# A change to a kernel

A Trainium2 kernel in raw Bass for eight cores. Each change is traced through the code before it is run; then its result is given, and at the end why.

## The inputs

From the reference program:

~~~python
kernel_name = 'mk_cond_seq_d2_seqx_r2_253ef5'
~~~

The reference program's inputs, by name, type and shape, before any split over the cores:

~~~text
x: float32 [4, 1024, 512]
itok_B_34_63: int32 [4]
fside_Bx16xSxS_0: float32 [4, 16, 1024, 1024]
condB_theta: float32 [4]
condB_phi: float32 [4]
mask_Bx1xSxS_bk0: bool [4, 1, 1024, 1024]
L0_cond_W_ada: float32 [512, 1024]
L0_cond_b_ada: float32 [1024]
L0_cond_Wq: float32 [512, 512]
L0_cond_bq: float32 [512]
L0_cond_Wk: float32 [512, 512]
L0_cond_bk: float32 [512]
L0_cond_Wv: float32 [512, 512]
L0_cond_bv: float32 [512]
L0_cond_Wo: float32 [512, 512]
L0_cond_bo: float32 [512]
L0_cond_W1: float32 [512, 2048]
L0_cond_b1: float32 [2048]
L0_cond_W2: float32 [2048, 512]
L0_cond_b2: float32 [512]
L0_cond_g2: float32 [512]
L0_cond_beta2: float32 [512]
~~~

## The kernel

This version passes the check below. Parts that the changes do not touch are left out, as marked.

~~~python
import math
import numpy as np
import concourse.bass as bass
from concourse import mybir
from concourse.alu_op_type import AluOpType as ALU
ACT = mybir.ActivationFunctionType
F32 = mybir.dt.float32
F32R = mybir.dt.float32r
BF16 = mybir.dt.bfloat16
U8 = mybir.dt.uint8
I32 = mybir.dt.int32
CORES = 8
P = 128
B, S, D, H, F = 4, 1024, 512, 16, 2048
SHARE = CORES // B
OWN = S // SHARE
CH = 512
NC = S // CH
DH = D // H
KT = D // P
FT = F // P
GH = P // DH
NG = H // GH
NT = OWN // P
NK = S // P
UNITS = NG * NT
STEPS = UNITS * GH
HALVES = 2 * UNITS
HALF = D // 2
TERMS = 3
RING = 13
PROJ = 1 + NC
PROJ_MM = TERMS * KT
EPS = 1e-5
MASKED = -1e30
RESCALE = 4000.0
TWO_PI = 2.0 * math.pi
SIN_MAX = 3.1415925
ROUND = 1.5 * 2.0 ** 23
GELU = 1.702
LAG = 2
NU = 4
WRING = 4
ADA_W = DH
WARM_X, WARM_PROJ = 43, 10
KB = 1024
PARAMS = (("freq", HALF // P), ("turns", 2), ("b_ada", 2 * KT), ("bq", NG), ("bk", NG), ("b1", FT), ("g2", KT), ("beta2", KT))
SPLIT = ((0, 0), (0, 1), (1, 0))
def wait_if(eng, sem, value):
    if value > 0:
        eng.wait_ge(sem, value)
# ... lines 52 to 63 left out
def build_program(nc, io):
    mem = Memory(nc)
    new, put = mem.new, mem.put
    ident = new("ident", [P, P])
    identr = new("identr", [P, P], F32R)
    small = {n: new(n, s, d) for n, s, d in (
# ... lines 70 to 73 left out
        ("stats", [P, NK, 6], F32), ("mom", [P, NK, 2], F32), ("rstd", [P, NK], F32), ("nmr", [P, NK], F32),
        ("stats2", [P, NT, 6], F32), ("mom2", [P, NT, 2], F32), ("rstd2", [P, NT], F32),
        ("negmax", [P, STEPS], F32), ("half_max", [P, GH], F32), ("rowsum", [P, 2, GH], F32), ("rinv", [P, 2, GH], F32),
        ("eps", [P, 1], F32), ("rb", [P, P], F32), ("rbT", [P, P], F32), ("cn", [P, 2, P], F32),
        ("silu", [P, KT, ADA_W], F32), ("ada_row", [P, 2 * P], F32))}
    tok_i, tim, quo, rem, quo_hi, ang, turn_, trig = (small[n] for n in (
        "tok_i", "tim", "quo", "rem", "quo_hi", "ang", "turn", "trig"))
    scale1, shift, bqs, b1s, nsin, stats, mom, rstd, nmr = (small[n] for n in (
        "scale1", "shift", "bqs", "b1s", "nsin", "stats", "mom", "rstd", "nmr"))
    stats2, mom2, rstd2, silu, ada_row = (small[n] for n in ("stats2", "mom2", "rstd2", "silu", "ada_row"))
    eps, negmax, half_max, rowsum, rinv, rb, rbT, cn = (small[n] for n in (
        "eps", "negmax", "half_max", "rowsum", "rinv", "rb", "rbT", "cn"))
    params, at = {}, 0
    for n, width in PARAMS:
        params[n] = small["params"][:, at:at + width]
        at += width
    freq, turns, bada, bq, bk, b1, g2, beta2 = (params[n] for n, _ in PARAMS)
# ... lines 91 to 98 left out
    wqk = [put(at_wqk + p * 4 * KB, f"wqk{p}", [P, 2, KT, P], F32R) for p in range(2)]
    wqk_raw = put(at_wraw, "wqk_raw", [P, 2, KT, P])
# ... lines 101 to 103 left out
    maskneg = put(at_mask, "maskneg", [P, NT, S], BF16)
    ctx = [put(at_c + p * 8 * KB, f"ctx{p}", [P, NG, OWN], F32R) for p in range(2)]
# ... lines 106 to 109 left out
    mask8 = put(at_q + 4 * KB, "mask8", [P, NT, S], U8)
# ... lines 111 to 114 left out
    bo, b2 = (put(at_wraw + i * 2 * KB, n, [P, D]) for i, n in enumerate(("bo", "b2")))
    x2 = put(at_mask, "x2", [P, NT, D])
    hn = put(at_stage, "hn", [P, D])
    hfull = put(at_stage + 2 * KB, "hfull", [P, KT, P])
    hT = [put(at_probT + p * 8 * KB, f"hT{p}", [P, KT, OWN], F32R) for p in range(2)]
    w_raw = [put(at_x[1] + r * 4 * KB, f"w_raw{r}", [P, 2, D]) for r in range(WRING)]
    w_part = [[put(a + p * 4 * KB, f"w_part{r}_{p}", [P, 2, D], F32R) for p in range(2)]
              for r, a in enumerate((at_k[1], at_q, at_probT + 16 * KB, at_probT + 24 * KB))]
# ... lines 123 to 126 left out
    ps_s = [nc.alloc_psum_tensor(f"ps_s{j}", [P, CH], F32) for j in range(GH)]
    ps_pT = [nc.alloc_psum_tensor(f"ps_pT{r}", [P, CH], F32) for r in range(2)]
    ps_x, ps_ctx = (nc.alloc_psum_tensor(n, [P, CH], F32) for n in ("ps_x", "ps_ctx"))
    ps_o = [ps_x, ps_x, ps_pT[0], ps_x]
    ps_u = [ps_pT[1], ps_ctx, ps_pT[0], ps_x]
    sem = nc.alloc_semaphore
    cond_loaded, bv_loaded, wv_loaded, mask_loaded = (sem(n) for n in ("cond_loaded", "bv_loaded", "wv_loaded", "mask_loaded"))
# ... lines 134 to 145 left out
    wv_hi, wv_lo, v_mm, v_done = (sem(n) for n in ("wv_hi", "wv_lo", "v_mm", "v_done"))
    wq_hi, wk_hi, wq_lo, wk_lo = (sem(n) for n in ("wq_hi", "wk_hi", "wq_lo", "wk_lo"))
    proj_mm, proj_hi, proj_lo = (sem(n) for n in ("proj_mm", "proj_hi", "proj_lo"))
    mask_done, mask_added, qk_done, half_done, max_done, exp_done = (sem(n) for n in (
        "mask_done", "mask_added", "qk_done", "half_done", "max_done", "exp_done"))
    pT_ready = sem("pT_ready")
    pT_out = [sem(f"pT_out{h}") for h in range(2)]
    sum_checked = sem("sum_checked")
    rinv_done, rb_done, rb_turned, rbT_out, pv_done, cn_done, c_hi, c_lo = (sem(n) for n in (
        "rinv_done", "rb_done", "rb_turned", "rbT_out", "pv_done", "cn_done", "c_hi", "c_lo"))
    wo_hi, wo_lo, o_mm, x2_done, ln2_step, mom2_done, std2_done, hn_done = (sem(n) for n in (
        "wo_hi", "wo_lo", "o_mm", "x2_done", "ln2_step", "mom2_done", "std2_done", "hn_done"))
    hT_ready, h_aff, h_hi, h_lo = (sem(n) for n in ("hT_ready", "h_aff", "h_hi", "h_lo"))
    w_hi, w_lo, u_mm, sig_done, u_done, u_hi, u_lo = (sem(n) for n in ("w_hi", "w_lo", "u_mm", "sig_done", "u_done", "u_hi", "u_lo"))
    b1s_done, nsin_done, x2b_done, y_mm, y_done, cos_done, rot_done, out_done = (sem(n) for n in (
        "b1s_done", "nsin_done", "x2b_done", "y_mm", "y_done", "cos_done", "rot_done", "out_done"))
    SC = 1.0 / math.sqrt(DH)
    EARLY = [("proj", 0), ("proj", 1), ("v", 0), ("v", 1), ("v", 2), ("v", 3), ("proj", 2)]
    TURN_AT = 4
    V_AT = {0: (4, 5), 1: (6, 7)}
    early_bank = {("proj", 0): ps_x, ("proj", 1): ps_ctx, ("v", 0): ps_x, ("v", 1): ps_ctx, ("v", 2): ps_x,
                  ("v", 3): ps_ctx, ("proj", 2): ps_x, ("v", 4): ps_ctx, ("v", 5): ps_x, ("v", 6): ps_ctx, ("v", 7): ps_x}
    PROJ_AT = {2: (3, 0, 12), 3: (4, 0, 12), 4: (5, 0, 6), 5: (5, 6, 12)}
    for a, first in ((2, 7), (3, 15)):
        for i, (start, n) in enumerate(((first, 2), (first + 2, 3), (first + 5, 3))):
            for k in range(n):
                PROJ_AT[start + k] = (PROJ * a + i, k * PROJ_MM // n, (k + 1) * PROJ_MM // n)
    WQ_AT, WK_AT = {4: 2, 12: 3}, {6: 2, 15: 3}
    WO_AT, WO_PIECES = 24, 6
    FIRST_O = UNITS - NT
    def on_act(s, half):
        return half == 0 or s % GH == 1
    def wo_piece(x, i):
        lo, hi = (i * KT * D // WO_PIECES // 2 * 2, (i + 1) * KT * D // WO_PIECES // 2 * 2)
        return x[:].rearrange("p k n -> p (k n)")[:, lo:hi]
    def part_of(n, p):
        a, i = divmod(n, PROJ)
        return qp[a % 2][p][:] if i == 0 else kp[a % 2][p][:, (i - 1) * CH:i * CH]
    def bias_of(n):
        a, i = divmod(n, PROJ)
        return bqs[:, a:a + 1] if i == 0 else bk[:, a:a + 1]
    def proj_bank(n):
        return early_bank[("proj", n)][:] if n < PROJ else ps_x[:]
    def turned_unit(g):
        w = g // 2 - 1
        return w if 0 <= w < UNITS else None
    def weighted_unit(g):
        w = g // 2 - 2
        return w if 0 <= w < UNITS else None
    def finished_unit(g):
        w = g // 2 - 3
        return w if g % 2 == 0 and 0 <= w < UNITS else None
    AHEAD = WRING - LAG + 1
    ROTATE_AT = range(4, 4 + 2 * NT, 2)
    EARLY_U, EARLY_T = 2, 2
    block = nc.Block()
    with block:
        @block.sync
        def _(sp):
            def load_x(i):
                c, r = divmod(i, NK // 4)
                sp.dma_start(xin[c][:, 2 * r:2 * r + 2, :], io["x"][:, 2 * i:2 * i + 2, :]).then_inc(x_loaded[i], 16)
# ... lines 208 to 224 left out
                else:
                    sp.wait_ge(wo_lo, WO_PIECES)
                sp.dma_start(w_raw[r][:], io["W12"][f]).then_inc(w_loaded[r], 16)
            load_x(0)
            load_x(1)
            for kt in range(KT):
                sp.dma_start(ada[:, kt], io["W_ada"][kt * P:(kt + 1) * P, :]).then_inc(ada_loaded[kt], 16)
# ... lines 232 to 242 left out
            for g in range(HALVES):
# ... lines 244 to 247 left out
                            load_bias(s + RING)
                if g in (2, 8):
                    load_wqk(2 if g == 2 else 3)
                if g == WO_AT - 1:
                    sp.wait_ge(proj_mm, NG * PROJ)
                    sp.dma_start(wo_raw[:], io["Wo"]).then_inc(wo_loaded, 16)
                    sp.wait_ge(wk_lo, NG)
# ... lines 255 to 265 left out
        def _(pool):
# ... lines 267 to 269 left out
                               pattern=[[-1, P]], channel_multiplier=1).then_inc(ident_step, 1)
            pool.wait_ge(ident_step, 2)
            pool.tensor_copy(identr[:], ident[:]).then_inc(ident_step, 1)
            def turn_mask(t):
                pool.wait_ge(mask_loaded, 16)
                pool.tensor_scalar(maskneg[:, t, :], mask8[:, t, :], MASKED, None, ALU.mult).then_inc(mask_done, 1)
            def low_wk(a):
                pool.wait_ge(wk_hi, a + 1)
                pool.tensor_tensor(wqk[1][:, 1], wqk_raw[:, 1], wqk[0][:, 1].bitcast(F32), ALU.subtract).then_inc(wk_lo, 1)
            def low_context(w):
                pool.wait_ge(c_hi, w + 1)
                a, t = divmod(w, NT)
                cols = slice(t * P, (t + 1) * P)
                pool.tensor_tensor(ctx[1][:, a, cols], cn[:, w % 2, :], ctx[0][:, a, cols].bitcast(F32), ALU.subtract).then_inc(c_lo, 1)
            def low_w(f):
                r = f % WRING
                pool.wait_ge(w_hi, f + 1)
                pool.tensor_tensor(w_part[r][1][:], w_raw[r][:], w_part[r][0][:].bitcast(F32), ALU.subtract).then_inc(w_lo, 1)
            for kt in range(KT):
                pool.wait_ge(wv_hi, kt + 1)
                pool.tensor_tensor(wv[1][:, kt], wv_raw[:, kt], wv[0][:, kt].bitcast(F32), ALU.subtract).then_inc(wv_lo, 1)
            turn_mask(0)
            for s in range(STEPS):
                un, j = divmod(s, GH)
                if j == 0 and 0 < un < NT:
                    turn_mask(un)
                if j == 0 and un < NT:
                    pool.wait_ge(mask_done, un + 1)
                pool.wait_ge(bias_loaded[s % RING], 16 * (s // RING + 1))
                pool.tensor_tensor(row[s % RING][:], row[s % RING][:], maskneg[:, un % NT, :], ALU.add).then_inc(mask_added, 1)
                if s == GH - 1:
                    low_wk(1)
                    pool.tensor_scalar(b1s[:], b1, GELU, None, ALU.mult).then_inc(b1s_done, 1)
                    pool.tensor_scalar(nsin[:], trig[:, 0, 2:4], -1.0, None, ALU.mult).then_inc(nsin_done, 1)
                for g, a in WK_AT.items():
                    if s == 2 * g + 4:
                        low_wk(a)
                if j == 1 and un >= 4:
                    low_context(un - 4)
            for w in (UNITS - 4, UNITS - 3):
                low_context(w)
            low_w(0)
            low_w(1)
            low_context(UNITS - 2)
            low_context(UNITS - 1)
            low_w(2)
            low_w(3)
            for t in range(NT):
                pool.wait_ge(hn_done, t + 1)
                pool.wait_ge(rows_loaded, 16 * 2)
                pool.tensor_tensor(x2[:, t, :], x2[:, t, :], b2[:], ALU.add).then_inc(x2b_done, 1)
            for f in range(WRING, FT):
                low_w(f)
        @block.tensor
        def _(pe):
            def project(n, lo, hi):
# ... lines 326 to 376 left out
                        tr = pe.transpose(ps_pT[half][:, m * P:(m + 1) * P], row[s % RING][:, kt * P:(kt + 1) * P], ident[:])
                    tr.then_inc(pT_ready, 1)
            def turn_rb(w):
                pe.wait_ge(rb_done, w + 1)
                if w == 0:
                    pe.wait_ge(v_done, NK)
                wait_if(pe, cn_done, w)
                pe.transpose(ps_ctx[:, P:2 * P], rb[:], ident[:]).then_inc(rb_turned, 1)
            def context(w, tiles):
                a = w // NT
                if 0 in tiles:
                    pe.wait_ge(pT_out[0], GH * (w + 1))
                    pe.wait_ge(rbT_out, w + 1)
                    pe.wait_ge(v_done, NK)
                if NK // 2 in tiles:
                    pe.wait_ge(pT_out[1], GH * (w + 1))
                for kt in tiles:
                    for j in range(GH):
# ... lines 395 to 458 left out
            for g in range(HALVES + 2):
# ... lines 460 to 466 left out
                    else:
                        pe.wait_ge(v_done, {4: 4, 6: 5, 7: 6}[i])
                    values_of(i)
                if w1 is not None:
                    turn(GH * w1 + 2 * half)
                if half == 0 and w2 is not None:
                    turn_rb(w2)
                if g in PROJ_AT:
                    n, lo, hi = PROJ_AT[g]
                    if lo == 0:
                        if n == PROJ:
                            pe.wait_ge(v_done, NK)
                        pe.wait_ge(proj_lo, n)
                    project(n, lo, hi)
                if g == 2 * FIRST_O + 7:
                    output(0)
                if g == HALVES + 1:
                    output(1)
                if w1 is not None:
                    turn(GH * w1 + 2 * half + 1)
                if w2 is not None:
                    context(w2, range(half * NK // 2, (half + 1) * NK // 2))
            def hidden(f, lo, hi):
                r, cols = f % WRING, slice(lo * P, hi * P)
                if lo == 0:
# ... lines 492 to 508 left out
                mm.then_inc(y_mm, 1)
            turn_h(0)
            turn_rb(UNITS - 1)
            context(UNITS - 1, range(NK))
            output(2)
            turn_h(1)
            output(3)
            turn_h(2)
            for f in range(len(ps_u)):
                if f == EARLY_U:
                    turn_h(NT - 1)
                hidden(f, 0, EARLY_T)
            for f in range(FT + LAG):
                if f < len(ps_u):
                    hidden(f, EARLY_T, NT)
# ... lines 524 to 531 left out
        def copy_out(eng, do, s, half):
            un, j = divmod(s, GH)
            eng.wait_ge(pT_ready, 2 * s + half + 1)
            wait_if(eng, pv_done, un - 1)
            do(probT[un % 2][:, j, half * (NK // 2):(half + 1) * (NK // 2), :],
               ps_pT[half][:].rearrange("p (m q) -> p m q", q=P)).then_inc(pT_out[half], 1)
        @block.vector
        def _(dve):
# ... lines 540 to 603 left out
            def low_wq(a):
                dve.wait_ge(wq_hi, a + 1)
                dve.scalar_tensor_tensor(out=wqk[1][:, 0].rearrange("p k n -> p (k n)"), in0=wqk_raw[:, 0].rearrange("p k n -> p (k n)"), scalar=SC,
                                         in1=wqk[0][:, 0].rearrange("p k n -> p (k n)").bitcast(F32),
                                         op0=ALU.mult, op1=ALU.subtract).then_inc(wq_lo, 1)
            def low_proj(n):
                dve.wait_ge(proj_hi, n + 1)
                dve.scalar_tensor_tensor(out=part_of(n, 1), in0=proj_bank(n), scalar=bias_of(n), in1=part_of(n, 0).bitcast(F32),
                                         op0=ALU.add, op1=ALU.subtract).then_inc(proj_lo, 1)
            def add_bv(i):
                dve.wait_ge(v_mm, i + 1)
                if i == 0:
                    dve.wait_ge(bv_loaded, 16)
                dve.tensor_tensor(vst[:, i, :], early_bank[("v", i)][:], bv[:], ALU.add).then_inc(v_done, 1)
# ... lines 618 to 641 left out
            low_wq(0)
            for kt in range(KT):
                parts_own(kt)
            dve.wait_ge(wk_hi, 1)
            dve.tensor_tensor(wqk[1][:, 1], wqk_raw[:, 1], wqk[0][:, 1].bitcast(F32), ALU.subtract).then_inc(wk_lo, 1)
            stats_x(2)
            low_proj(0)
            stats_x(3)
# ... lines 650 to 658 left out
            add_bv(3)
            low_proj(2)
            low_wq(1)
            def softmax_in(g, j):
                un, half = divmod(g, 2)
                s = GH * un + j
                keys = slice(half * CH, (half + 1) * CH)
# ... lines 666 to 673 left out
                                             ALU.min, negmax[:, s:s + 1]).then_inc(max_done, 1)
            def inverse(w):
                dve.wait_ge(exp_done, GH * (w + 1))
                wait_if(dve, rb_turned, w)
                dve.scalar_tensor_tensor(out=rowsum[:, w % 2, :], in0=negmax[:, GH * w:GH * (w + 1)], scalar=-0.1 * MASKED,
                                         in1=rowsum[:, w % 2, :], op0=ALU.is_lt, op1=ALU.mult).then_inc(sum_checked, 1)
                dve.wait_ge(sum_checked, w + 1)
                dve.reciprocal(rinv[:, w % 2, :], rowsum[:, w % 2, :]).then_inc(rinv_done, 1)
            def finish_context(w):
                dve.wait_ge(pv_done, w + 1)
                wait_if(dve, c_lo, w - 1)
                dve.tensor_tensor(cn[:, w % 2, :], ps_ctx[:, 0:P], rbT[:], ALU.mult).then_inc(cn_done, 1)
            def out_of(s, half):
                if not on_act(s, half):
                    copy_out(dve, dve.tensor_copy, s, half)
            lns2 = [0]
            def ln2_link(ins):
                lns2[0] += 1
                ins.then_inc(ln2_step, 1)
                dve.wait_ge(ln2_step, lns2[0])
            def residual(t):
                dve.wait_ge(o_mm, t + 1)
                dve.wait_ge(rows_loaded, 16 * 2)
                dve.wait_ge(mask_added, STEPS)
                dve.tensor_tensor(x2[:, t, :], ps_o[t][:], bo[:], ALU.add).then_inc(x2_done, 1)
                dve.wait_ge(x2_done, t + 1)
                ln2_link(dve.bn_stats(stats2[:, t, :], x2[:, t, :]))
                dve.bn_aggr(mom2[:, t, :], stats2[:, t, :]).then_inc(mom2_done, 1)
            def normalise_h(t):
                dve.wait_ge(std2_done, t + 1)
                ln2_link(dve.reciprocal(rstd2[:, t:t + 1], rstd2[:, t:t + 1]))
                wait_if(dve, hT_ready, t)
                dve.tensor_scalar(hn[:], x2[:, t, :], mom2[:, t, 0:1], rstd2[:, t:t + 1], ALU.subtract, ALU.mult).then_inc(hn_done, 1)
            def low_h(t):
                dve.wait_ge(h_hi, t + 1)
                cols = slice(t * P, (t + 1) * P)
                dve.tensor_tensor(hT[1][:, :, cols], hfull[:], hT[0][:, :, cols].bitcast(F32), ALU.subtract).then_inc(h_lo, 1)
            def low_wo(i):
                dve.wait_ge(wo_hi, i + 1)
                dve.tensor_tensor(wo_piece(wo[1], i), wo_piece(wo_raw, i), wo_piece(wo[0], i).bitcast(F32), ALU.subtract).then_inc(wo_lo, 1)
            for g in range(HALVES):
                w1, w3 = turned_unit(g), finished_unit(g)
                half = g % 2
                if g == 1:
                    add_bv(5)
                if g == 2:
                    add_bv(7)
                if w3 is not None:
                    finish_context(w3)
                softmax_in(g, 0)
                softmax_in(g, 1)
                if w1 is not None:
# ... lines 726 to 729 left out
                softmax_in(g, 3)
                if g < 2:
                    add_bv(4 + 2 * g)
                if g in PROJ_AT and PROJ_AT[g][2] == PROJ_MM:
                    low_proj(PROJ_AT[g][0])
                if w1 is not None:
                    out_of(GH * w1 + 2 * half + 1, 1)
                if g in WQ_AT:
                    low_wq(WQ_AT[g])
                if 0 <= g - WO_AT < WO_PIECES:
                    low_wo(g - WO_AT)
            finish_context(UNITS - 3)
            residual(0)
            out_of(STEPS - 4, 1)
            normalise_h(0)
            out_of(STEPS - 2, 1)
            inverse(UNITS - 1)
            out_of(STEPS - 1, 1)
            residual(1)
            finish_context(UNITS - 2)
            low_h(0)
            normalise_h(1)
            finish_context(UNITS - 1)
            residual(2)
            low_h(1)
            normalise_h(2)
            residual(3)
            low_h(2)
            normalise_h(3)
            low_h(3)
            def add_sine(t, yv, ov, m, e):
                sn = (trig[:, 0, 2 + m:3 + m], nsin[:, m:m + 1])[e]
                return dve.scalar_tensor_tensor(out=ov[:, :, m, e], in0=yv[:, :, m, 1 - e], scalar=sn,
# ... lines 763 to 777 left out
                                         op0=ALU.add, op1=ALU.mult).then_inc(u_done, 1)
                dve.wait_ge(u_hi, f + 1)
                dve.tensor_tensor(u[f % NU][1][:], uf[f % 2][:], u[f % NU][0][:].bitcast(F32), ALU.subtract).then_inc(u_lo, 1)
            def finish(t):
                dve.wait_ge(rot_done, t + 1)
                dve.wait_ge(y_mm, NT * (FT - 2) + 2 * (t + 1))
                yv = ps_s[t][:].rearrange("p (g m e) -> p g m e", m=2, e=2)
# ... lines 785 to 794 left out
                finish(t)
        @block.scalar
        def _(act):
            act.dma_start(tok_i[:], io["tok"]).then_inc(cond_loaded, 16)
            act.dma_start(small["params"][:], io["params"]).then_inc(cond_loaded, 16)
            def root_x(i):
                act.wait_ge(mom_done, i + 1)
                act.activation(rstd[:, 2 * i:2 * i + 2], mom[:, 2 * i:2 * i + 2, 1], ACT.Sqrt, bias=eps[:, 0:1]).then_inc(std_done, 1)
            def high_wq(a):
                act.wait_ge(wqk_loaded, 16 * (a + 1))
                wait_if(act, proj_mm, PROJ * (a - 1) + 1 if a else 0)
                act.activation(wqk[0][:, 0], wqk_raw[:, 0], ACT.Copy, scale=SC).then_inc(wq_hi, 1)
# ... lines 807 to 810 left out
            def high_proj(n):
                act.wait_ge(proj_mm, n + 1)
                if n == 0:
                    act.wait_ge(bqs_done, 1)
                if n == PROJ:
                    act.wait_ge(mask_done, NT)
                if n == PROJ + 1:
                    act.wait_ge(wv_lo, KT)
                act.activation(part_of(n, 0), proj_bank(n), ACT.Identity, bias=bias_of(n)).then_inc(proj_hi, 1)
            def normal_x(m):
                act.wait_ge(nmr_done, m - NK // 2 + 1)
                act.activation(xin[1][:, m - NK // 2, :], xin[1][:, m - NK // 2, :], ACT.Identity,
                               scale=rstd[:, m:m + 1], bias=nmr[:, m:m + 1]).then_inc(xn_other, 1)
# ... lines 824 to 852 left out
            high_proj(1)
            for m in range(NK // 2, NK):
                normal_x(m)
            for kt in range(KT):
                parts_other(kt)
            high_proj(2)
            high_wq(1)
            high_wk(1)
            def exponential(s):
                un, j = divmod(s, GH)
# ... lines 863 to 867 left out
            def out_of(s):
                for half in range(2):
                    if on_act(s, half):
                        copy_out(act, act.copy, s, half)
            def broadcast_rb(w):
                act.wait_ge(rinv_done, w + 1)
                wait_if(act, rb_turned, w)
                act.copy(rb[:].rearrange("p (j d) -> p j d", j=GH), rinv[:, w % 2, :].unsqueeze(2).to_broadcast([P, GH, DH])).then_inc(rb_done, 1)
            def rb_out(w):
                act.wait_ge(rb_turned, w + 1)
                wait_if(act, cn_done, w)
                act.copy(rbT[:], ps_ctx[:, P:2 * P]).then_inc(rbT_out, 1)
            def high_context(w):
                a, t = divmod(w, NT)
                act.wait_ge(cn_done, w + 1)
                if w == 0:
                    act.wait_ge(v_mm, NK)
                act.copy(ctx[0][:, a, t * P:(t + 1) * P], cn[:, w % 2, :]).then_inc(c_hi, 1)
            def high_wo(i):
                act.wait_ge(wo_loaded, 16)
                act.wait_ge(qk_done, 2 * (UNITS - NT))
                act.wait_ge(proj_mm, NG * PROJ)
                act.copy(wo_piece(wo[0], i), wo_piece(wo_raw, i)).then_inc(wo_hi, 1)
# ... lines 891 to 900 left out
            def root_h(t):
                act.wait_ge(mom2_done, t + 1)
                act.activation(rstd2[:, t:t + 1], mom2[:, t, 1:2], ACT.Sqrt, bias=eps[:, 0:1]).then_inc(std2_done, 1)
# ... lines 904 to 908 left out
                                         scale=g2[:, kt:kt + 1], bias=beta2[:, kt:kt + 1])
                aff.then_inc(h_aff, 1)
            def high_h(t):
                act.wait_ge(h_aff, t + 1)
                if t == 0:
                    act.wait_ge(pv_done, UNITS - 1)
                act.copy(hT[0][:, :, t * P:(t + 1) * P], hfull[:]).then_inc(h_hi, 1)
            for g in range(HALVES):
                half = g % 2
                projected = PROJ_AT[g][0] if g in PROJ_AT and PROJ_AT[g][2] == PROJ_MM else None
                w0, w1, w2, w3 = g // 2, turned_unit(g), weighted_unit(g), finished_unit(g)
                if half == 0 and w1 is not None:
                    exponential(GH * w1 + 2)
                    out_of(GH * w1)
                    if w2 is not None:
                        rb_out(w2)
                    exponential(GH * w1 + 3)
                    if projected is not None:
                        high_proj(projected)
                    out_of(GH * w1 + 1)
                    if w3 is not None:
                        high_context(w3)
                if half == 1:
                    if w1 is not None:
                        out_of(GH * w1 + 2)
                    exponential(GH * w0)
                    exponential(GH * w0 + 1)
                    if projected is not None:
                        high_proj(projected)
                    if w1 is not None:
                        out_of(GH * w1 + 3)
                        broadcast_rb(w1)
                if g in WQ_AT:
                    high_wq(WQ_AT[g])
                if g in WK_AT:
                    high_wk(WK_AT[g])
                if 0 <= g - WO_AT < WO_PIECES:
                    high_wo(g - WO_AT)
            exponential(STEPS - 2)
            out_of(STEPS - 4)
            rb_out(UNITS - 2)
            exponential(STEPS - 1)
            out_of(STEPS - 3)
            high_context(UNITS - 3)
            out_of(STEPS - 2)
            root_h(0)
            split_w(0)
            out_of(STEPS - 1)
            broadcast_rb(UNITS - 1)
            high_context(UNITS - 2)
            rb_out(UNITS - 1)
            root_h(1)
            affine_h(0)
            high_h(0)
            split_w(1)
            high_context(UNITS - 1)
            affine_h(1)
            high_h(1)
            root_h(2)
            split_w(2)
            affine_h(2)
            high_h(2)
            root_h(3)
            split_w(3)
            affine_h(3)
            high_h(3)
            act.wait_ge(b1s_done, 1)
            def cosines(t):
                act.wait_ge(x2b_done, t + 1)
                act.wait_ge(pv_done, UNITS)
# ... lines 979 to 994 left out
def kernel(**inputs):
# ... lines 996 to 1024 left out
    io = {n: nc.dram_tensor(f"in_{n}", a.shape, mybir.dt.from_np(a.dtype), kind="ExternalInput").ap() for n, a in arrays[0].items()}
    io["out"] = nc.dram_tensor("out", [OWN, D], F32, kind="ExternalOutput").ap()
# ... lines 1027 to 1034 left out
~~~

## The check

Each version is built for the chip and then run in the instruction-level simulator with its race detector on. The run must end, and the outputs must be finite and agree with the reference within bounds. A version can fail by a data race, a semaphore race, a deadlock, NaN or inf, wrong values, a read of memory that it has not written, or a refusal by the build. The simulator fills memory that was never written with NaN and refuses most reads of bytes that still belong to an earlier tile.

## Change 1, to the kernel above

~~~diff
--- before.py
+++ after.py
@@ -41,6 +41,7 @@
 LAG = 2
 NU = 4
 WRING = 4
+NCN = 4
 ADA_W = DH
 WARM_X, WARM_PROJ = 43, 10
 KB = 1024
@@ -74,15 +75,15 @@
         ("stats", [P, NK, 6], F32), ("mom", [P, NK, 2], F32), ("rstd", [P, NK], F32), ("nmr", [P, NK], F32),
         ("stats2", [P, NT, 6], F32), ("mom2", [P, NT, 2], F32), ("rstd2", [P, NT], F32),
         ("negmax", [P, STEPS], F32), ("half_max", [P, GH], F32), ("rowsum", [P, 2, GH], F32), ("rinv", [P, 2, GH], F32),
-        ("eps", [P, 1], F32), ("rb", [P, P], F32), ("rbT", [P, P], F32), ("cn", [P, 2, P], F32),
+        ("eps", [P, 1], F32), ("poison", [P, NT], F32), ("rbT", [P, P], F32), ("cn", [P, NCN, P], F32),
         ("silu", [P, KT, ADA_W], F32), ("ada_row", [P, 2 * P], F32))}
     tok_i, tim, quo, rem, quo_hi, ang, turn_, trig = (small[n] for n in (
         "tok_i", "tim", "quo", "rem", "quo_hi", "ang", "turn", "trig"))
     scale1, shift, bqs, b1s, nsin, stats, mom, rstd, nmr = (small[n] for n in (
         "scale1", "shift", "bqs", "b1s", "nsin", "stats", "mom", "rstd", "nmr"))
     stats2, mom2, rstd2, silu, ada_row = (small[n] for n in ("stats2", "mom2", "rstd2", "silu", "ada_row"))
-    eps, negmax, half_max, rowsum, rinv, rb, rbT, cn = (small[n] for n in (
-        "eps", "negmax", "half_max", "rowsum", "rinv", "rb", "rbT", "cn"))
+    eps, negmax, half_max, rowsum, rinv, poison, rbT, cn = (small[n] for n in (
+        "eps", "negmax", "half_max", "rowsum", "rinv", "poison", "rbT", "cn"))
     params, at = {}, 0
     for n, width in PARAMS:
         params[n] = small["params"][:, at:at + width]
@@ -150,12 +151,11 @@
         "mask_done", "mask_added", "qk_done", "half_done", "max_done", "exp_done"))
     pT_ready = sem("pT_ready")
     pT_out = [sem(f"pT_out{h}") for h in range(2)]
-    sum_checked = sem("sum_checked")
-    rinv_done, rb_done, rb_turned, rbT_out, pv_done, cn_done, c_hi, c_lo = (sem(n) for n in (
-        "rinv_done", "rb_done", "rb_turned", "rbT_out", "pv_done", "cn_done", "c_hi", "c_lo"))
+    rinv_done, rb_turned, rbT_out, pv_done, cn_done, c_hi, c_lo, poison_done = (sem(n) for n in (
+        "rinv_done", "rb_turned", "rbT_out", "pv_done", "cn_done", "c_hi", "c_lo", "poison_done"))
     wo_hi, wo_lo, o_mm, x2_done, ln2_step, mom2_done, std2_done, hn_done = (sem(n) for n in (
         "wo_hi", "wo_lo", "o_mm", "x2_done", "ln2_step", "mom2_done", "std2_done", "hn_done"))
-    hT_ready, h_aff, h_hi, h_lo = (sem(n) for n in ("hT_ready", "h_aff", "h_hi", "h_lo"))
+    hT_ready, h_aff, h_late, h_hi, h_lo = (sem(n) for n in ("hT_ready", "h_aff", "h_late", "h_hi", "h_lo"))
     w_hi, w_lo, u_mm, sig_done, u_done, u_hi, u_lo = (sem(n) for n in ("w_hi", "w_lo", "u_mm", "sig_done", "u_done", "u_hi", "u_lo"))
     b1s_done, nsin_done, x2b_done, y_mm, y_done, cos_done, rot_done, out_done = (sem(n) for n in (
         "b1s_done", "nsin_done", "x2b_done", "y_mm", "y_done", "cos_done", "rot_done", "out_done"))
@@ -165,14 +165,15 @@
     V_AT = {0: (4, 5), 1: (6, 7)}
     early_bank = {("proj", 0): ps_x, ("proj", 1): ps_ctx, ("v", 0): ps_x, ("v", 1): ps_ctx, ("v", 2): ps_x,
                   ("v", 3): ps_ctx, ("proj", 2): ps_x, ("v", 4): ps_ctx, ("v", 5): ps_x, ("v", 6): ps_ctx, ("v", 7): ps_x}
-    PROJ_AT = {2: (3, 0, 12), 3: (4, 0, 12), 4: (5, 0, 6), 5: (5, 6, 12)}
+    PROJ_AT = {2: (3, 0, 12), 3: (4, 0, 6), 4: (4, 6, 12), 5: (5, 0, 6), 6: (5, 6, 12)}
     for a, first in ((2, 7), (3, 15)):
         for i, (start, n) in enumerate(((first, 2), (first + 2, 3), (first + 5, 3))):
             for k in range(n):
                 PROJ_AT[start + k] = (PROJ * a + i, k * PROJ_MM // n, (k + 1) * PROJ_MM // n)
     WQ_AT, WK_AT = {4: 2, 12: 3}, {6: 2, 15: 3}
-    WO_AT, WO_PIECES = 24, 6
+    WO_AT, WO_PIECES = 25, 5
     FIRST_O = UNITS - NT
+    OUTPUT_AT = {2 * FIRST_O + 6: 0, 2 * FIRST_O + 8: 1}
     def on_act(s, half):
         return half == 0 or s % GH == 1
     def wo_piece(x, i):
@@ -193,11 +194,12 @@
         w = g // 2 - 2
         return w if 0 <= w < UNITS else None
     def finished_unit(g):
-        w = g // 2 - 3
-        return w if g % 2 == 0 and 0 <= w < UNITS else None
+        w = (g - 5) // 2
+        return w if g % 2 == 1 and 0 <= w < UNITS else None
+    C_LAG = 6
     AHEAD = WRING - LAG + 1
     ROTATE_AT = range(4, 4 + 2 * NT, 2)
-    EARLY_U, EARLY_T = 2, 2
+    EARLY_T = 2
     block = nc.Block()
     with block:
         @block.sync
@@ -225,6 +227,8 @@
                 else:
                     sp.wait_ge(wo_lo, WO_PIECES)
                 sp.dma_start(w_raw[r][:], io["W12"][f]).then_inc(w_loaded[r], 16)
+            sp.dma_start(tok_i[:], io["tok"]).then_inc(cond_loaded, 16)
+            sp.dma_start(small["params"][:], io["params"]).then_inc(cond_loaded, 16)
             load_x(0)
             load_x(1)
             for kt in range(KT):
@@ -248,7 +252,7 @@
                             load_bias(s + RING)
                 if g in (2, 8):
                     load_wqk(2 if g == 2 else 3)
-                if g == WO_AT - 1:
+                if g == 23:
                     sp.wait_ge(proj_mm, NG * PROJ)
                     sp.dma_start(wo_raw[:], io["Wo"]).then_inc(wo_loaded, 16)
                     sp.wait_ge(wk_lo, NG)
@@ -270,9 +274,6 @@
                                pattern=[[-1, P]], channel_multiplier=1).then_inc(ident_step, 1)
             pool.wait_ge(ident_step, 2)
             pool.tensor_copy(identr[:], ident[:]).then_inc(ident_step, 1)
-            def turn_mask(t):
-                pool.wait_ge(mask_loaded, 16)
-                pool.tensor_scalar(maskneg[:, t, :], mask8[:, t, :], MASKED, None, ALU.mult).then_inc(mask_done, 1)
             def low_wk(a):
                 pool.wait_ge(wk_hi, a + 1)
                 pool.tensor_tensor(wqk[1][:, 1], wqk_raw[:, 1], wqk[0][:, 1].bitcast(F32), ALU.subtract).then_inc(wk_lo, 1)
@@ -280,7 +281,7 @@
                 pool.wait_ge(c_hi, w + 1)
                 a, t = divmod(w, NT)
                 cols = slice(t * P, (t + 1) * P)
-                pool.tensor_tensor(ctx[1][:, a, cols], cn[:, w % 2, :], ctx[0][:, a, cols].bitcast(F32), ALU.subtract).then_inc(c_lo, 1)
+                pool.tensor_tensor(ctx[1][:, a, cols], cn[:, w % NCN, :], ctx[0][:, a, cols].bitcast(F32), ALU.subtract).then_inc(c_lo, 1)
             def low_w(f):
                 r = f % WRING
                 pool.wait_ge(w_hi, f + 1)
@@ -288,38 +289,30 @@
             for kt in range(KT):
                 pool.wait_ge(wv_hi, kt + 1)
                 pool.tensor_tensor(wv[1][:, kt], wv_raw[:, kt], wv[0][:, kt].bitcast(F32), ALU.subtract).then_inc(wv_lo, 1)
-            turn_mask(0)
             for s in range(STEPS):
                 un, j = divmod(s, GH)
-                if j == 0 and 0 < un < NT:
-                    turn_mask(un)
                 if j == 0 and un < NT:
                     pool.wait_ge(mask_done, un + 1)
                 pool.wait_ge(bias_loaded[s % RING], 16 * (s // RING + 1))
                 pool.tensor_tensor(row[s % RING][:], row[s % RING][:], maskneg[:, un % NT, :], ALU.add).then_inc(mask_added, 1)
                 if s == GH - 1:
-                    low_wk(1)
                     pool.tensor_scalar(b1s[:], b1, GELU, None, ALU.mult).then_inc(b1s_done, 1)
                     pool.tensor_scalar(nsin[:], trig[:, 0, 2:4], -1.0, None, ALU.mult).then_inc(nsin_done, 1)
                 for g, a in WK_AT.items():
-                    if s == 2 * g + 4:
+                    if s == 2 * g + 12:
                         low_wk(a)
-                if j == 1 and un >= 4:
-                    low_context(un - 4)
-            for w in (UNITS - 4, UNITS - 3):
+                if j == 1 and un >= C_LAG:
+                    low_context(un - C_LAG)
+            for w in range(UNITS - C_LAG, UNITS - 1):
                 low_context(w)
             low_w(0)
-            low_w(1)
-            low_context(UNITS - 2)
             low_context(UNITS - 1)
-            low_w(2)
-            low_w(3)
+            for f in range(1, WRING):
+                low_w(f)
             for t in range(NT):
                 pool.wait_ge(hn_done, t + 1)
                 pool.wait_ge(rows_loaded, 16 * 2)
                 pool.tensor_tensor(x2[:, t, :], x2[:, t, :], b2[:], ALU.add).then_inc(x2b_done, 1)
-            for f in range(WRING, FT):
-                low_w(f)
         @block.tensor
         def _(pe):
             def project(n, lo, hi):
@@ -377,17 +370,19 @@
                         tr = pe.transpose(ps_pT[half][:, m * P:(m + 1) * P], row[s % RING][:, kt * P:(kt + 1) * P], ident[:])
                     tr.then_inc(pT_ready, 1)
             def turn_rb(w):
-                pe.wait_ge(rb_done, w + 1)
+                pe.wait_ge(rinv_done, w + 1)
                 if w == 0:
                     pe.wait_ge(v_done, NK)
                 wait_if(pe, cn_done, w)
-                pe.transpose(ps_ctx[:, P:2 * P], rb[:], ident[:]).then_inc(rb_turned, 1)
+                for j in range(GH):
+                    tr = pe.matmul(ps_ctx[j * DH:(j + 1) * DH, P:2 * P], rinv[:, w % 2, j:j + 1].to_broadcast([P, DH]), ident[:], start=True, stop=True)
+                    tr.then_inc(rb_turned, 1)
             def context(w, tiles):
                 a = w // NT
                 if 0 in tiles:
                     pe.wait_ge(pT_out[0], GH * (w + 1))
+                    pe.wait_ge(v_done, NK)
                     pe.wait_ge(rbT_out, w + 1)
-                    pe.wait_ge(v_done, NK)
                 if NK // 2 in tiles:
                     pe.wait_ge(pT_out[1], GH * (w + 1))
                 for kt in tiles:
@@ -467,10 +462,14 @@
                     else:
                         pe.wait_ge(v_done, {4: 4, 6: 5, 7: 6}[i])
                     values_of(i)
+                if w2 is not None and half == 0:
+                    turn_rb(w2)
                 if w1 is not None:
                     turn(GH * w1 + 2 * half)
-                if half == 0 and w2 is not None:
-                    turn_rb(w2)
+                if w2 is not None:
+                    context(w2, range(half * NK // 2, (half + 1) * NK // 2))
+                if w1 is not None:
+                    turn(GH * w1 + 2 * half + 1)
                 if g in PROJ_AT:
                     n, lo, hi = PROJ_AT[g]
                     if lo == 0:
@@ -478,14 +477,8 @@
                             pe.wait_ge(v_done, NK)
                         pe.wait_ge(proj_lo, n)
                     project(n, lo, hi)
-                if g == 2 * FIRST_O + 7:
-                    output(0)
-                if g == HALVES + 1:
-                    output(1)
-                if w1 is not None:
-                    turn(GH * w1 + 2 * half + 1)
-                if w2 is not None:
-                    context(w2, range(half * NK // 2, (half + 1) * NK // 2))
+                if g in OUTPUT_AT:
+                    output(OUTPUT_AT[g])
             def hidden(f, lo, hi):
                 r, cols = f % WRING, slice(lo * P, hi * P)
                 if lo == 0:
@@ -509,15 +502,16 @@
                 mm.then_inc(y_mm, 1)
             turn_h(0)
             turn_rb(UNITS - 1)
+            output(2)
             context(UNITS - 1, range(NK))
-            output(2)
             turn_h(1)
+            hidden(0, 0, EARLY_T)
             output(3)
+            hidden(1, 0, EARLY_T)
             turn_h(2)
-            for f in range(len(ps_u)):
-                if f == EARLY_U:
-                    turn_h(NT - 1)
-                hidden(f, 0, EARLY_T)
+            hidden(2, 0, EARLY_T)
+            hidden(3, 0, EARLY_T)
+            turn_h(3)
             for f in range(FT + LAG):
                 if f < len(ps_u):
                     hidden(f, EARLY_T, NT)
@@ -606,6 +600,13 @@
                 dve.scalar_tensor_tensor(out=wqk[1][:, 0].rearrange("p k n -> p (k n)"), in0=wqk_raw[:, 0].rearrange("p k n -> p (k n)"), scalar=SC,
                                          in1=wqk[0][:, 0].rearrange("p k n -> p (k n)").bitcast(F32),
                                          op0=ALU.mult, op1=ALU.subtract).then_inc(wq_lo, 1)
+            def low_wk(a):
+                dve.wait_ge(wk_hi, a + 1)
+                dve.tensor_tensor(wqk[1][:, 1], wqk_raw[:, 1], wqk[0][:, 1].bitcast(F32), ALU.subtract).then_inc(wk_lo, 1)
+            def low_w(f):
+                r = f % WRING
+                dve.wait_ge(w_hi, f + 1)
+                dve.tensor_tensor(w_part[r][1][:], w_raw[r][:], w_part[r][0][:].bitcast(F32), ALU.subtract).then_inc(w_lo, 1)
             def low_proj(n):
                 dve.wait_ge(proj_hi, n + 1)
                 dve.scalar_tensor_tensor(out=part_of(n, 1), in0=proj_bank(n), scalar=bias_of(n), in1=part_of(n, 0).bitcast(F32),
@@ -642,8 +643,7 @@
             low_wq(0)
             for kt in range(KT):
                 parts_own(kt)
-            dve.wait_ge(wk_hi, 1)
-            dve.tensor_tensor(wqk[1][:, 1], wqk_raw[:, 1], wqk[0][:, 1].bitcast(F32), ALU.subtract).then_inc(wk_lo, 1)
+            low_wk(0)
             stats_x(2)
             low_proj(0)
             stats_x(3)
@@ -659,6 +659,7 @@
             add_bv(3)
             low_proj(2)
             low_wq(1)
+            low_wk(1)
             def softmax_in(g, j):
                 un, half = divmod(g, 2)
                 s = GH * un + j
@@ -674,15 +675,13 @@
                                              ALU.min, negmax[:, s:s + 1]).then_inc(max_done, 1)
             def inverse(w):
                 dve.wait_ge(exp_done, GH * (w + 1))
-                wait_if(dve, rb_turned, w)
-                dve.scalar_tensor_tensor(out=rowsum[:, w % 2, :], in0=negmax[:, GH * w:GH * (w + 1)], scalar=-0.1 * MASKED,
-                                         in1=rowsum[:, w % 2, :], op0=ALU.is_lt, op1=ALU.mult).then_inc(sum_checked, 1)
-                dve.wait_ge(sum_checked, w + 1)
+                wait_if(dve, rb_turned, GH * (w - 1))
                 dve.reciprocal(rinv[:, w % 2, :], rowsum[:, w % 2, :]).then_inc(rinv_done, 1)
             def finish_context(w):
                 dve.wait_ge(pv_done, w + 1)
-                wait_if(dve, c_lo, w - 1)
-                dve.tensor_tensor(cn[:, w % 2, :], ps_ctx[:, 0:P], rbT[:], ALU.mult).then_inc(cn_done, 1)
+                dve.wait_ge(rbT_out, w + 1)
+                wait_if(dve, c_lo, w - NCN + 1)
+                dve.tensor_tensor(cn[:, w % NCN, :], ps_ctx[:, 0:P], rbT[:], ALU.mult).then_inc(cn_done, 1)
             def out_of(s, half):
                 if not on_act(s, half):
                     copy_out(dve, dve.tensor_copy, s, half)
@@ -695,7 +694,12 @@
                 dve.wait_ge(o_mm, t + 1)
                 dve.wait_ge(rows_loaded, 16 * 2)
                 dve.wait_ge(mask_added, STEPS)
-                dve.tensor_tensor(x2[:, t, :], ps_o[t][:], bo[:], ALU.add).then_inc(x2_done, 1)
+                if t == 0:
+                    first_head = negmax[:, 0:GH * NT].rearrange("p (t j) -> p t j", j=GH)[:, :, 0]
+                    dve.tensor_scalar(poison[:], first_head, -MASKED, 0.0, ALU.mult, ALU.mult).then_inc(poison_done, 1)
+                    dve.wait_ge(poison_done, 1)
+                dve.scalar_tensor_tensor(out=x2[:, t, :], in0=ps_o[t][:], scalar=poison[:, t:t + 1], in1=bo[:], op0=ALU.add, op1=ALU.add
+                                         ).then_inc(x2_done, 1)
                 dve.wait_ge(x2_done, t + 1)
                 ln2_link(dve.bn_stats(stats2[:, t, :], x2[:, t, :]))
                 dve.bn_aggr(mom2[:, t, :], stats2[:, t, :]).then_inc(mom2_done, 1)
@@ -711,6 +715,11 @@
             def low_wo(i):
                 dve.wait_ge(wo_hi, i + 1)
                 dve.tensor_tensor(wo_piece(wo[1], i), wo_piece(wo_raw, i), wo_piece(wo[0], i).bitcast(F32), ALU.subtract).then_inc(wo_lo, 1)
+            def affine_h(t):
+                dve.wait_ge(hT_ready, t + 1)
+                for kt in range(KT):
+                    dve.tensor_scalar(hfull[:, kt, :], ps_s[t][:, kt * P:(kt + 1) * P], g2[:, kt:kt + 1], beta2[:, kt:kt + 1],
+                                      ALU.mult, ALU.add).then_inc(h_late, 1)
             for g in range(HALVES):
                 w1, w3 = turned_unit(g), finished_unit(g)
                 half = g % 2
@@ -718,8 +727,6 @@
                     add_bv(5)
                 if g == 2:
                     add_bv(7)
-                if w3 is not None:
-                    finish_context(w3)
                 softmax_in(g, 0)
                 softmax_in(g, 1)
                 if w1 is not None:
@@ -730,32 +737,36 @@
                 softmax_in(g, 3)
                 if g < 2:
                     add_bv(4 + 2 * g)
+                if w1 is not None:
+                    out_of(GH * w1 + 2 * half + 1, 1)
+                if w3 is not None:
+                    finish_context(w3)
                 if g in PROJ_AT and PROJ_AT[g][2] == PROJ_MM:
                     low_proj(PROJ_AT[g][0])
-                if w1 is not None:
-                    out_of(GH * w1 + 2 * half + 1, 1)
                 if g in WQ_AT:
                     low_wq(WQ_AT[g])
                 if 0 <= g - WO_AT < WO_PIECES:
                     low_wo(g - WO_AT)
-            finish_context(UNITS - 3)
+            out_of(STEPS - 4, 1)
             residual(0)
-            out_of(STEPS - 4, 1)
+            out_of(STEPS - 3, 1)
+            inverse(UNITS - 1)
+            out_of(STEPS - 2, 1)
             normalise_h(0)
-            out_of(STEPS - 2, 1)
-            inverse(UNITS - 1)
             out_of(STEPS - 1, 1)
+            finish_context(UNITS - 2)
             residual(1)
-            finish_context(UNITS - 2)
+            normalise_h(1)
             low_h(0)
-            normalise_h(1)
+            residual(2)
             finish_context(UNITS - 1)
-            residual(2)
+            normalise_h(2)
             low_h(1)
-            normalise_h(2)
+            affine_h(2)
             residual(3)
             low_h(2)
             normalise_h(3)
+            affine_h(3)
             low_h(3)
             def add_sine(t, yv, ov, m, e):
                 sn = (trig[:, 0, 2 + m:3 + m], nsin[:, m:m + 1])[e]
@@ -778,6 +789,8 @@
                                          op0=ALU.add, op1=ALU.mult).then_inc(u_done, 1)
                 dve.wait_ge(u_hi, f + 1)
                 dve.tensor_tensor(u[f % NU][1][:], uf[f % 2][:], u[f % NU][0][:].bitcast(F32), ALU.subtract).then_inc(u_lo, 1)
+                if WRING <= f + AHEAD < FT:
+                    low_w(f + AHEAD)
             def finish(t):
                 dve.wait_ge(rot_done, t + 1)
                 dve.wait_ge(y_mm, NT * (FT - 2) + 2 * (t + 1))
@@ -795,8 +808,6 @@
                 finish(t)
         @block.scalar
         def _(act):
-            act.dma_start(tok_i[:], io["tok"]).then_inc(cond_loaded, 16)
-            act.dma_start(small["params"][:], io["params"]).then_inc(cond_loaded, 16)
             def root_x(i):
                 act.wait_ge(mom_done, i + 1)
                 act.activation(rstd[:, 2 * i:2 * i + 2], mom[:, 2 * i:2 * i + 2, 1], ACT.Sqrt, bias=eps[:, 0:1]).then_inc(std_done, 1)
@@ -812,11 +823,13 @@
                 act.wait_ge(proj_mm, n + 1)
                 if n == 0:
                     act.wait_ge(bqs_done, 1)
-                if n == PROJ:
-                    act.wait_ge(mask_done, NT)
                 if n == PROJ + 1:
                     act.wait_ge(wv_lo, KT)
                 act.activation(part_of(n, 0), proj_bank(n), ACT.Identity, bias=bias_of(n)).then_inc(proj_hi, 1)
+            def turn_mask(t):
+                if t == 0:
+                    act.wait_ge(mask_loaded, 16)
+                act.activation(maskneg[:, t, :], mask8[:, t, :], ACT.Copy, scale=MASKED).then_inc(mask_done, 1)
             def normal_x(m):
                 act.wait_ge(nmr_done, m - NK // 2 + 1)
                 act.activation(xin[1][:, m - NK // 2, :], xin[1][:, m - NK // 2, :], ACT.Identity,
@@ -853,9 +866,13 @@
             high_proj(1)
             for m in range(NK // 2, NK):
                 normal_x(m)
+            turn_mask(0)
             for kt in range(KT):
                 parts_other(kt)
+            turn_mask(1)
             high_proj(2)
+            for t in range(2, NT):
+                turn_mask(t)
             high_wq(1)
             high_wk(1)
             def exponential(s):
@@ -869,12 +886,8 @@
                 for half in range(2):
                     if on_act(s, half):
                         copy_out(act, act.copy, s, half)
-            def broadcast_rb(w):
-                act.wait_ge(rinv_done, w + 1)
-                wait_if(act, rb_turned, w)
-                act.copy(rb[:].rearrange("p (j d) -> p j d", j=GH), rinv[:, w % 2, :].unsqueeze(2).to_broadcast([P, GH, DH])).then_inc(rb_done, 1)
             def rb_out(w):
-                act.wait_ge(rb_turned, w + 1)
+                act.wait_ge(rb_turned, GH * (w + 1))
                 wait_if(act, cn_done, w)
                 act.copy(rbT[:], ps_ctx[:, P:2 * P]).then_inc(rbT_out, 1)
             def high_context(w):
@@ -882,7 +895,7 @@
                 act.wait_ge(cn_done, w + 1)
                 if w == 0:
                     act.wait_ge(v_mm, NK)
-                act.copy(ctx[0][:, a, t * P:(t + 1) * P], cn[:, w % 2, :]).then_inc(c_hi, 1)
+                act.copy(ctx[0][:, a, t * P:(t + 1) * P], cn[:, w % NCN, :]).then_inc(c_hi, 1)
             def high_wo(i):
                 act.wait_ge(wo_loaded, 16)
                 act.wait_ge(qk_done, 2 * (UNITS - NT))
@@ -909,35 +922,32 @@
                                          scale=g2[:, kt:kt + 1], bias=beta2[:, kt:kt + 1])
                 aff.then_inc(h_aff, 1)
             def high_h(t):
-                act.wait_ge(h_aff, t + 1)
+                if t < 2:
+                    act.wait_ge(h_aff, t + 1)
                 if t == 0:
                     act.wait_ge(pv_done, UNITS - 1)
                 act.copy(hT[0][:, :, t * P:(t + 1) * P], hfull[:]).then_inc(h_hi, 1)
             for g in range(HALVES):
                 half = g % 2
-                projected = PROJ_AT[g][0] if g in PROJ_AT and PROJ_AT[g][2] == PROJ_MM else None
-                w0, w1, w2, w3 = g // 2, turned_unit(g), weighted_unit(g), finished_unit(g)
+                w0, w1 = g // 2, turned_unit(g)
                 if half == 0 and w1 is not None:
                     exponential(GH * w1 + 2)
+                    if weighted_unit(g) is not None:
+                        rb_out(weighted_unit(g))
                     out_of(GH * w1)
-                    if w2 is not None:
-                        rb_out(w2)
+                    if finished_unit(g - 1) is not None:
+                        high_context(finished_unit(g - 1))
                     exponential(GH * w1 + 3)
-                    if projected is not None:
-                        high_proj(projected)
                     out_of(GH * w1 + 1)
-                    if w3 is not None:
-                        high_context(w3)
                 if half == 1:
                     if w1 is not None:
                         out_of(GH * w1 + 2)
                     exponential(GH * w0)
                     exponential(GH * w0 + 1)
-                    if projected is not None:
-                        high_proj(projected)
                     if w1 is not None:
                         out_of(GH * w1 + 3)
-                        broadcast_rb(w1)
+                if g in PROJ_AT and PROJ_AT[g][2] == PROJ_MM:
+                    high_proj(PROJ_AT[g][0])
                 if g in WQ_AT:
                     high_wq(WQ_AT[g])
                 if g in WK_AT:
@@ -945,33 +955,33 @@
                 if 0 <= g - WO_AT < WO_PIECES:
                     high_wo(g - WO_AT)
             exponential(STEPS - 2)
+            rb_out(UNITS - 2)
             out_of(STEPS - 4)
-            rb_out(UNITS - 2)
+            high_context(UNITS - 3)
             exponential(STEPS - 1)
             out_of(STEPS - 3)
-            high_context(UNITS - 3)
             out_of(STEPS - 2)
             root_h(0)
             split_w(0)
             out_of(STEPS - 1)
-            broadcast_rb(UNITS - 1)
             high_context(UNITS - 2)
             rb_out(UNITS - 1)
-            root_h(1)
             affine_h(0)
             high_h(0)
+            root_h(1)
+            high_context(UNITS - 1)
             split_w(1)
-            high_context(UNITS - 1)
             affine_h(1)
             high_h(1)
             root_h(2)
             split_w(2)
-            affine_h(2)
+            act.wait_ge(h_late, KT)
             high_h(2)
             root_h(3)
             split_w(3)
-            affine_h(3)
+            act.wait_ge(h_late, 2 * KT)
             high_h(3)
+            act.activation(quo[:], eps[:], ACT.Sigmoid)
             act.wait_ge(b1s_done, 1)
             def cosines(t):
                 act.wait_ge(x2b_done, t + 1)
~~~

### Trace

1. Hunks in diff order.
- Constants: `NCN = 4`. Small tiles: `rb` out, `poison` [P,4] in, `cn` grows from 2 to 4 slots, a net of +544 bytes per partition.
- Semaphores: `sum_checked`, `rb_done` out; `poison_done`, `h_late` in.
- Schedule: `PROJ_AT` for n=4,5 moves; Wo in 5 pieces from g=25; `OUTPUT_AT` = {30:0, 32:1}; `finished_unit` on odd g; `C_LAG = 6`.
- SP: takes the `tok_i` and `params` loads; the Wo load stays at g=23.
- Pool: loses `turn_mask`, `low_wk(1)` and `low_w(4..15)`; later `low_wk(2/3)` and `low_context`.
- PE: `turn_rb` becomes four matmuls; the g loop and the tail are reordered.
- DVE: gains `low_wk(1)`, `low_w(4..15)`, `affine_h(2/3)`, poison; `inverse` is shorter; finish order changes.
- ACT: gains `turn_mask`, loses `broadcast_rb`; tail order changes; a Sigmoid into `quo`.
Left out in part: kernel, Memory.new, exponential, hidden, second, output, turn, turn_h, split_w, load_w, load_wqk, context, softmax_in and others.

2. `turn_rb`. Stationary is `rinv[:, w % 2, j:j + 1].to_broadcast([P, DH])`, K=128, M=32; moving is `ident`, N=128. Row d of quadrant j receives rinv[q, j] at column q, which is what the transpose of `rb` gave. Output starts are partitions 0, 32, 64, 96, legal column tiles. Both operands are SBUF F32, the output PSUM F32. Does `start=True` spoil sums in columns 0:P of `ps_ctx`? The Trainium skill's PSUM page says it clears the written-bits of the whole bank in that quadrant, not the data. `wait_if(pe, cn_done, w)` puts it after unit w-1 was read, and `context(w)` begins later behind `rbT_out`. No open group is hit.

3. Counts. Each matmul increments `rb_turned`, so four per unit. `rb_out(w)` waits 4(w+1). `inverse(w)` waits 4(w-1): w=2 waits 4, that is unit 0, the last user of slot 0; w=15 waits 56, unit 13. These agree.

4. The removed `broadcast_rb` carried a wait on `rinv_done`. Could exponential(8) overwrite `rowsum[:, 0]` before inverse(0) reads it? It runs at ACT g=5. At g=4 ACT executes `rb_out(0)`, waiting `rb_turned` 4, and PE's `turn_rb(0)` waited `rinv_done` 1. For unit 15, `rb_out(13)` at g=30 precedes exponential(60) at g=31. Ordered.

5. `cn` ring. `finish_context(w)` waits `c_lo` w-3: w=4 needs low_context(0), w=15 needs 11. Pool runs low_context(0..9) at un=6..15, then 10..14, then 15. DVE at g=31 (w=13) needs `c_lo` 10, Pool at s=61; row 61 reuses the slot of s=48, turned at g=26. DVE's w=14 comes after the loop and needs low_context(10), behind s=63, whose slot belonged to s=50, turned at g=27. No cycle. DVE covers 0..13 in the loop, then 14, 15; ACT covers 0..12 at g=6..30, then 13, 14, 15.

6. `low_wk` on Pool: a=2 at s=24, a=3 at s=42. Row 24 needs turn(11) at g=7; project(7) at g=9 follows. Row 42 needs turn(29) at g=16; project(10) starts at g=17. SP's load_wqk(3) at g=8 may wait for `wk_lo` 3; the bias loads shown at `load_bias(s + RING)` for s=11 would be issued by g=7, though their enclosing lines are left out. Two engines increment `wk_lo`: DVE 0 and 1, Pool 2 and 3. `high_wk(2)` presumably waits on projections that need `wk_lo` 2; its body is left out.

7. Projection. n=4 ends at g=4, n=5 at g=6. `high_wq(2)` at g=4 waits `proj_mm` 4, done at g=2. project(5) waits `proj_lo` 5, DVE g=4. Unit 4's scores start at g=8. Fine.

8. Mask. ACT reads U8 `mask8`, scales by MASKED and writes BF16. `mask8` shares bytes with qp of a=1, and the `mask_done` wait before high_proj(3) is gone. All four masks precede `high_wq(1)` on ACT, a strict FIFO; DVE's `low_wq(1)` waits `wq_hi` 2, and project(3) needs that part. Closed. Whether another tile lived at `at_mask` when ACT writes earlier than Pool did is on left-out lines.

9. Poison. Columns 0,4,8,12 of `negmax` are head 0 of units 0..3, one per row tile t. Ordinary values times 1e30 stay finite, times 0 gives 0. A fully masked row has 1e30·1e30 = inf, times 0 NaN, matching the former zero sum and infinite reciprocal in effect. The negmax writes are covered by `exp_done` in inverse(14). `poison_done` is waited on. Residual has one PSUM tensor and SBUF inputs starting at partition 0.

10. Wo pieces: bounds 0, 408, 818, 1228, 1638, 2048, complete. DVE finishes at g=29; output(0) is at g=30.

11. output(2) now precedes context(15) and its `pT_out[0]` 64 wait. Tile t=2 needs ctx of unit 14, so `high_context(14)`, which ACT issues after out_of(63); half 0 is always ACT's. Those copies are complete, in FIFO order, before output(2) reads that ctx.

12. hidden(3,0,2) writes `ps_x` before turn_h(3). Is residual(3)'s read done? The weight part 3 passes through `split_w(3)`, after `root_h(3)` with `mom2_done` 4, after `x2_done` 4; Pool's low_w(3) follows. hidden must consume that part, though its wait is unseen. hidden(2) on `ps_pT[0]` follows turn_h(2), which needs hn of t=2. hidden(1) on `ps_ctx` follows output(3), which needs unit 15's cn.

13. Tail liveness. hidden(0) needs low_h(1); DVE reaches it after finish_context(15) and normalise_h(2), needing context(15), output(2) and root_h(2), which ACT issues after high_h(1). PE has issued turn_h(1) already. DVE's affine_h(2) needs turn_h(2), reached after output(3), whose inputs do not need affine_h(2). ACT then passes `h_late` 4, root_h(3), split_w(3), releasing hidden(3), then turn_h(3) and affine_h(3). No cycle.

14. `hfull`: affine_h(2) follows low_h(1), affine_h(3) follows low_h(2), each behind that tile's `h_hi`. `h_late` reaches 4 then 8. `h_aff` now stops at 2; a left-out wait for more would hang, but none is printed.

15. `w_lo` has two producers. DVE's low_w(4) comes after u(1), whose `u_mm` follows all four early hidden calls, hence Pool's four increments. f=1..12 supplies 4..15. DVE at f waits for a split needing second(f-1), in PE iteration f+1; hidden(f+1) needs part f+1, made at f-2. It progresses.

16. The Sigmoid into `quo` has an unseen shape; its readers finished early. The moved DMAs still give `cond_loaded` 32.

17. No fault follows from the printed lines. The riskiest new access is hidden(3) on `ps_x`, closed by `root_h(3)` before `split_w(3)`; next is output(2) on `ps_pT[0]`. The remaining risk lies in left-out waits and aliases. The forecast is a pass.

Verdict before the run: it passes the check (chance of passing: 77 in 100).

### Result

The version passed the check. It also gave the right result on a Trainium2 chip.

## Why change 1 passed

A near version failed with a data race:

~~~text
PsumBankConflict: PSUM bank conflict (core 0): Activation READ(ps_ctx) and the earlier PE WRITE(ps_ctx) both use PSUM bank 7, partitions 0-31, and nothing orders them: the earlier instruction is PE instruction #370 and engine Activation is only synchronized with PE instructions through #357.
Prior Instruction I-1002 :  PE Matmult out=[dt.float32@ps_ctx_set:[[512, 32], [1, 128]]] in=[dt.float32@probT0_111_set+384:[[4096, 128], [1, 128]], dt.float32@vst_97_set+1536:[[4096, 128], [1, 32]]] start_tensor_calc=False stop_tensor_calc=False tile_size=(128, 32) tile_position=(0, 0) 
[cut]
~~~

From that version to this one (the hunks that bear on the fault; 6 others are left out):

~~~diff
--- before.py
+++ after.py
@@ -383,5 +383,5 @@
                     pe.wait_ge(pT_out[0], GH * (w + 1))
                     pe.wait_ge(v_done, NK)
-                    wait_if(pe, cn_done, w)
+                    pe.wait_ge(rbT_out, w + 1)
                 if NK // 2 in tiles:
                     pe.wait_ge(pT_out[1], GH * (w + 1))
~~~

PSUM bank `ps_ctx` holds two things: context sums in columns 0:P and the turned reciprocals in P:2P. ACT reads the second part in `act.copy(rbT[:], ps_ctx[:, P:2 * P])`, and PE then writes the first part in `context(w)`. The columns are disjoint, but the Trainium skill's PSUM page has engines collide per bank and 32-partition quadrant, whatever the address.

`pe.wait_ge(rbT_out, w + 1)` in `context` keeps this version right: no context matmul of unit w starts until ACT's copy is complete. In the other direction `wait_if(pe, cn_done, w)` in `turn_rb` holds the new matmuls until DVE has finished with the previous unit.

The near version had `wait_if(pe, cn_done, w)` in `context` instead. That only repeated the wait already made in `turn_rb`, and said nothing of the copy of unit w. Its message names this pair: an ACT read of `ps_ctx` against PE instruction #370, a matmul of `probT0` with `vst`, in bank 7, partitions 0-31, with ACT synchronized only through #357. The rule comes from the skill page, and the message applies it. The kernel before the change had the `rbT_out` wait too. The version also gave the right result on the chip.

The trace in hindsight. The forecast was right. Step 2 carried it, by "`context(w)` begins later behind `rbT_out`", but used that line only for written-bits and never asked about ACT's read of the same bank. Step 17 ranked `hidden(3)` on `ps_x` as riskiest and missed this pair. Recounted: waits of 4 and 56 on `rb_turned`, +544 bytes, Wo bounds 408, 818, 1228, 1638, `low_w` f=1..12. Steps 6, 8, 12 and 15 rested partly on left-out lines (`load_wqk`, tile addresses, `split_w`, `second`); the pass settles those doubts for the checker, and the chip run showed no fault from them.

To carry over. When a wait is moved or swapped around a PSUM bank that holds two products in disjoint columns, check that each engine's read of one product is complete before PE writes the other, since collisions go by bank and quadrant.
